# A change to a kernel

A Trainium2 kernel in raw Bass. Each change is traced through the code before it is run; then its result is given, and at the end why.

## The inputs

From the reference program:

~~~python
kernel_name = 'mk_hybrid_d1_jaxref_r8_6f90a3'
~~~

The reference program's inputs, by name, type and shape:

~~~text
L0_attn_a_x: float32 [4, 1024, 128]
L0_attn_a_w_attn: float32 [256, 128]
L0_attn_a_b_attn: float32 [256]
L0_attn_a_w_k2: float32 [128, 128]
L0_attn_a_b_k2: float32 [128]
L0_attn_a_w_proj: float32 [128, 128]
L0_attn_a_b_proj: float32 [128]
L0_attn_b_W_in: float32 [128, 512]
L0_attn_b_conv_w: float32 [256, 1, 4]
L0_attn_b_conv_b: float32 [256]
L0_attn_b_W_x: float32 [256, 96]
L0_attn_b_W_dt: float32 [64, 256]
L0_attn_b_b_dt: float32 [256]
L0_attn_b_A_log: float32 [256, 16]
L0_attn_b_D: float32 [256]
L0_attn_b_W_out: float32 [256, 128]
L0_ffn_sw1: float32 [128, 256]
L0_ffn_sw2: float32 [128, 256]
L0_ffn_sw3: float32 [256, 128]
L0_ffn_ew1: float32 [8, 128, 256]
L0_ffn_ew2: float32 [8, 128, 256]
L0_ffn_ew3: float32 [8, 256, 128]
L0_ffn_rw: float32 [128, 8]
L0_ffn_rb: float32 [8]
~~~

## The kernel

This version passes the check below. Parts that the changes do not touch are left out, as marked.

~~~python
from contextlib import ExitStack
import concourse.bass as bass
from concourse import mybir
ALU = mybir.AluOpType
ACT = mybir.ActivationFunctionType
AX = mybir.AxisListType
F32 = mybir.dt.float32
BF16 = mybir.dt.bfloat16
I32 = mybir.dt.int32
P = 128
B, T, D = 4, 1024, 128
N = B * T
HEADS, HD = 16, 8
GH = 4
GPB = HEADS // GH
GROUPS = B * GPB
BLK = T // P
PARTS = 3
COMBOS = PARTS * PARTS
KROWS = COMBOS * HD
MROW = 96
# ... lines 22 to 24 left out
UNIT = 512
UPT = UNIT // P
ds = bass.ds
class Mem:
    def __init__(self, nc, ctx, stage):
        self.nc, self.ctx, self.stage, self.sems = nc, ctx, stage, []
    def sb(self, name, shape, dt=F32):
        return self.ctx.enter_context(self.nc.sbuf_tensor(f"{self.stage}_{name}", shape, dt))
    def ps(self, name, shape, dt=F32):
        return self.ctx.enter_context(self.nc.psum_tensor(f"{self.stage}_{name}", shape, dt))
    def sem(self, name):
        self.sems.append(self.ctx.enter_context(self.nc.semaphore(f"{self.stage}_{name}")))
        return self.sems[-1]
# ... lines 38 to 43 left out
    def pair(self, name):
        return [self.sem(f"{name}{k}") for k in range(2)]
class Turns:
    def __init__(self, eng, name, strides, room=4, first=0):
        self.eng = eng
        self.kept = {s: eng.alloc_register(f"{name}_turn_x{s}") for s in strides}
        self.scratch = [eng.alloc_register(f"{name}_value{n}") for n in range(room)]
        self.held = {}
        for s, r in self.kept.items():
            eng.reg_mov(r, s * first)
    def step(self):
        self.held = {}
        for s, r in self.kept.items():
            self.eng.reg_add(r, r, s)
    def at(self, stride, c):
        if c == 0:
            return self.kept[stride]
        if (stride, c) in self.held:
            return self.held[stride, c]
        if len(self.held) == len(self.scratch):
            r = self.held.pop(next(iter(self.held)))
        else:
            r = self.scratch[len(self.held)]
        self.held[stride, c] = r
        self.eng.reg_add(r, self.kept[stride], c)
        return r
class Linear:
    def __init__(self, turns, i, a=1, b=0):
        self.turns, self.i, self.a, self.b = turns, i, a, b
    def __mul__(self, n):
        return Linear(self.turns, self.i, self.a * n, self.b * n)
    def __add__(self, n):
        return Linear(self.turns, self.i, self.a, self.b + n)
    def __sub__(self, n):
        return self + -n
def now(v):
    return v.turns.at(v.a, v.b) if isinstance(v, Linear) else v
def constants(nc, m, dram):
    c = {}
    c["ident"] = m.sb("ident", [P, P])
    c["identb"] = m.sb("identb", [P, P], BF16)
    c["mask_rows"] = m.sb("mask_rows", [P, P], BF16)
    c["mask_cols"] = m.sb("mask_cols", [P, P], BF16)
# ... lines 87 to 89 left out
    filled, made, zero_stored = m.sem("filled"), m.sem("made"), m.sem("zero_stored")
    with nc.Block() as block:
        @block.gpsimd
        def _(pool):
# ... lines 94 to 97 left out
            nc.gpsimd.affine_select(out=c["ident"][:], in_=c["ident"][:], compare_op=ALU.not_equal, fill=1.0,
                                    base=0, pattern=[[-1, P]], channel_multiplier=1).then_inc(made, 1)
            nc.gpsimd.affine_select(out=c["identb"][:], in_=c["identb"][:], compare_op=ALU.not_equal, fill=1.0,
                                    base=0, pattern=[[-1, P]], channel_multiplier=1).then_inc(made, 1)
            nc.gpsimd.affine_select(out=c["mask_rows"][:], in_=c["mask_rows"][:], compare_op=ALU.is_ge, fill=MINUS,
                                    base=0, pattern=[[-1, P]], channel_multiplier=1).then_inc(made, 1)
            nc.gpsimd.affine_select(out=c["mask_cols"][:], in_=c["mask_cols"][:], compare_op=ALU.is_ge, fill=MINUS,
                                    base=0, pattern=[[1, P]], channel_multiplier=-1).then_inc(made, 1)
            nc.gpsimd.affine_select(out=c["strict"][:], in_=c["strict"][:], compare_op=ALU.is_gt, fill=0.0,
                                    base=0, pattern=[[0, GH], [1, P]], channel_multiplier=-1).then_inc(made, 1)
            heads = c["same_head"][:].rearrange("p (g h d) -> p g h d", g=GPB, d=HD)
            for d in range(HD):
                nc.gpsimd.affine_select(out=heads, in_=heads, compare_op=ALU.not_equal, fill=1.0, base=-GH * d,
                                        pattern=[[-GH * HD, GPB], [-1, GH], [0, HD]], channel_multiplier=1).then_inc(made, 1)
# ... lines 112 to 118 left out
def project(nc, dram, c, a):
    with ExitStack() as ctx:
# ... lines 121 to 134 left out
        vp = [m.sb(f"vp{k}", [P, UPT, HEADS, HD + 1]) for k in range(2)]
# ... lines 136 to 143 left out
        bias_ready, ones_ready = m.sem("bias_ready"), m.sem("ones_ready")
        veps_ready, passed = m.pair("veps"), m.sem("passed")
# ... lines 146 to 155 left out
        with nc.Block() as block:
# ... lines 157 to 190 left out
            def _(dve):
# ... lines 192 to 216 left out
                def normalise(i, k):
# ... lines 218 to 221 left out
                    for j in range(UPT):
                        nc.vector.tensor_scalar(xn[k][:, j, :], x[k][:, j, :], mv[k][:, j, 0:1], rstd[k][:, j:j + 1],
                                                ALU.subtract, ALU.mult).then_inc(xn_ready[k], 1)
                def split_first(i, k):
# ... lines 226 to 235 left out
                    nc.vector.tensor_tensor(r[k][:], f[k][:], parts[k][:, :, 0, :], ALU.subtract).then_inc(rest1[k], 1)
# ... lines 237 to 239 left out
                with dve.Fori(0, B - 1) as i:
# ... lines 241 to 248 left out
            def _(pe):
                pe.wait_ge(w_loaded, 64)
                for j in range(3):
                    turned = nc.tensor.transpose(psw[:, j * P:(j + 1) * P], wrow[:, j, :], c["ident"][:])
                pe.wait_ge(w_ready, 3)
                for j in range(3):
                    turned = nc.tensor.matmul(psw[:, 3 * P + j:3 * P + j + 1],
                                              bperm[:, j, :],
                                              c["ident"][0:1, 0:1], start=True, stop=True)
                turned.then_inc(w_turned, 1)
                pe.wait_ge(w_ready, 7)
                with pe.Fori(0, B) as i:
                    for k in range(2):
                        pe.wait_ge(xn_ready[k], i * UPT + UPT)
                        pe.wait_ge(xT_ready[k], i)
                        for j in range(UPT):
                            turned = nc.tensor.transpose(psx[k][:, j * P:(j + 1) * P], xn[k][:, j, :], c["ident"][:])
                        turned.then_inc(xT_made[k], 1)
# ... lines 267 to 273 left out
            def _(act):
                act.wait_ge(bias_ready, 3)
                act.wait_ge(ones_ready, 3)
                def turned(i, k):
# ... lines 278 to 281 left out
                    nc.scalar.activation(vp[k][:, :, :, 0:HD].rearrange("p j h d -> p (j h) d"),
                                         xn[k][:].rearrange("p j (h d) -> p (j h) d", d=HD), ACT.Copy).then_inc(vp_ready[k], 1)
# ... lines 284 to 292 left out
                def second_part(i, k):
# ... lines 294 to 297 left out
                    act.dma_start(dram["fT"][:, :, (ds(i * T + k * UNIT, UNIT) if not isinstance(i, int) else slice(i * T + k * UNIT, i * T + (k + 1) * UNIT))].rearrange("q p t -> p q t"),
                                  f[k][:, 2:4, :]).then_inc(f_stored[k], 16)
                turned(0, 0)
                features(0, 0)
                with act.Fori(0, B - 1) as i:
                    for k in range(2):
                        turned(*ahead(i, k))
                        features(*ahead(i, k))
                        second_part(i, k)
                turned(B - 1, 1)
                features(B - 1, 1)
                for k in range(2):
                    second_part(B - 1, k)
                for k in range(2):
                    act.wait_ge(f_stored[k], B * 16)
            @block.gpsimd
            def _(pool):
                for k in range(2):
                    nc.gpsimd.memset(vp[k][:], 1.0).then_inc(ones_ready, 1)
                nc.gpsimd.memset(power[:], -0.5).then_inc(ones_ready, 1)
                pool.wait_ge(ones_ready, 3)
                def rstd_of(i, k):
                    pool.wait_ge(mean[k], i * UPT + UPT)
                    if not isinstance(i, int) or i + k:
                        pool.wait_ge(rstd_ready[1 - k], i + k)
                    pool.wait_ge(xn_ready[k], i * UPT)
                    pool.sem_inc(passed, 1)
                    nc.gpsimd.tensor_scalar(veps[:], mv[k][:, :, 1], EPS, 1.0, ALU.add, ALU.mult).then_inc(veps_ready[k], 1)
                    pool.wait_ge(veps_ready[k], i + 1)
                    nc.gpsimd.tensor_tensor(rstd[k][:], veps[:], power[:], ALU.pow).then_inc(rstd_ready[k], 1)
                def split_last(i, k):
                    pool.wait_ge(part2[k], i + 1)
                    nc.gpsimd.tensor_tensor(parts[k][:, :, 2, :], r[k][:], parts[k][:, :, 1, :], ALU.subtract).then_inc(part3[k], 1)
                for k in range(2):
                    rstd_of(0, k)
                with pool.Fori(0, B - 1) as i:
                    for k in range(2):
                        rstd_of(i + 1, k)
                        split_last(i, k)
                for k in range(2):
                    split_last(B - 1, k)
# ... lines 339 to 609 stand in the diff
def memory(nc, dram, c, a):
    with ExitStack() as ctx:
        m = Mem(nc, ctx, "mem")
        wrow, wT, wpad = m.sb("wrow", [P, P]), m.sb("wT", [P, P]), m.sb("wpad", [P, GPB, P])
        brow, bias2 = m.sb("brow", [P, P]), m.sb("bias2", [P, P])
        qs = [m.sb(f"qs{k}", [KROWS, GH, T], BF16) for k in range(2)]
        ks = [m.sb(f"ks{k}", [KROWS, GH, T], BF16) for k in range(2)]
        yt, vs, e = m.sb("yt", [P, BLK, D]), m.sb("vs", [P, BLK, D]), m.sb("e", [P, BLK, D])
        kaT, qaT, ka = m.sb("kaT", [P, T]), m.sb("qaT", [P, T]), m.sb("ka", [P, BLK, P])
        yT = m.sb("yT", [P, T])
        x, xb, x1 = m.sb("x", [P, BLK, D]), m.sb("xb", [P, BLK, D]), m.sb("x1", [P, BLK, D])
        state = m.sb("state", [P, BLK, HEADS, 32])
        am = [m.sb(f"am{s}", [P, GH, P]) for s in range(2)]
        ymT = m.sb("ymT", [P, GPB, T])
        ps_t, ps_state, ps_p = m.ps("ps_t", [P, T]), m.ps("ps_state", [P, P]), m.ps("ps_p", [P, HALF, P])
        ps_a = [m.ps(f"ps_a{s}", [P, GH, P]) for s in range(2)]
        ps_y = [m.ps(f"ps_y{s}", [P, HALF, P]) for s in range(2)]
        w_loaded, w_turned, w_ready, w_spread, filled = (m.sem(n) for n in ("w_ld", "w_turned", "w_ready", "w_spread", "filled"))
        bias_ready = m.sem("bias_ready")
        y_loaded, v_loaded, ka_loaded, qa_loaded, x_loaded = (m.sem(n) for n in ("y_ld", "v_ld", "ka_ld", "qa_ld", "x_ld"))
        qs_loaded, ks_loaded = m.pair("qs_ld"), m.pair("ks_ld")
        e_ready, ka_turned, ka_ready, y_turned, yT_ready = (m.sem(n) for n in ("e_ready", "ka_turned", "ka_ready", "y_turned", "yT_ready"))
        state_done, state_ready = m.sem("state_done"), m.sem("state_ready")
        a_done, a_ready, y_done, ym_ready = (m.sem(n) for n in ("a_done", "a_ready", "y_done", "ym_ready"))
        p_done, xb_ready, x1_ready, x1_stored, passed = (m.sem(n) for n in ("p_done", "xb_ready", "x1_ready", "x1_st", "passed"))
        split = [dram["parts"][q * PARTS:(q + 1) * PARTS].rearrange("s b (g d h) t -> (b g) s d (h t)", g=GPB, h=GH) for q in (2, 3)]
        yar = dram["yar"].rearrange("(b g) (j p) n -> b g p j n", b=B, p=P)
        def load_stack(sp, i, hg):
            k = hg % 2
            sp.wait_ge(a_done, i * 32 + (hg - 1) * 8 if hg >= 2 else i * 32)
            for s in range(PARTS):
                at = s * PARTS * HD
                sp.dma_start(qs[k][at:at + PARTS * HD],
                             split[0][i * GPB + hg, s].unsqueeze(0).broadcast_to([PARTS, HD, GH * T])).then_inc(qs_loaded[k], 16)
                sp.dma_start(ks[k][at:at + PARTS * HD], split[1][i * GPB + hg]).then_inc(ks_loaded[k], 16)
        def products(i, hg, b):
            t, k = hg * BLK + b, hg % 2
            if b == 0:
                nc.tensor.wait_ge(qs_loaded[k], now(i * (2 * PARTS * 16) + (hg // 2 + 1) * PARTS * 16))
                nc.tensor.wait_ge(ks_loaded[k], now(i * (2 * PARTS * 16) + (hg // 2 + 1) * PARTS * 16))
            nc.tensor.wait_ge(a_ready, now(i * 32 + t - 1) if t else now(i * 32))
            for h in range(GH):
                done = nc.tensor.matmul(ps_a[t % 2][:, h, :], ks[k][:, h, b * P:(b + 1) * P], qs[k][:, h, b * P:(b + 1) * P],
                                        start=True, stop=True)
            done.then_inc(a_done, 1)
        def outputs(i, hg, b):
            t, half = hg * BLK + b, b // HALF
            out = ps_y[half][:, b % HALF, :]
            if b % HALF == 0:
                if hg:
                    nc.tensor.wait_ge(ym_ready, now(i * 8 + hg * 2 - 1 + half))
# ... lines 661 to 667 left out
            for h in range(GH):
                at = (hg * GH + h) * HD
                done = nc.tensor.matmul(out[32 * h:32 * h + HD], e[:, b, at:at + HD], am[t % 2][:, h, :], start=False, stop=True)
            done.then_inc(y_done, 1)
        def add_state(i, b):
# ... lines 673 to 676 left out
            nc.tensor.matmul(ps_state[:], ka[:, b, :], e[:, b, :], start=b == 0, stop=True,
                             skip_group_check=b > 0).then_inc(state_done, 1)
        with nc.Block() as block:
            @block.sync
            def _(sp):
                sp.dma_start(wrow[:], a["w_proj"]).then_inc(w_loaded, 16)
                sp.dma_start(brow[:], a["b_proj"].rearrange("(o n) -> o n", o=1).broadcast_to([P, P])).then_inc(w_loaded, 16)
                with sp.Fori(0, B) as i:
                    sp.wait_ge(ka_turned, i)
                    sp.dma_start(kaT[:], dram["fT"][1, :, ds(i * T, T)]).then_inc(ka_loaded, 16)
                    sp.wait_ge(e_ready, i)
                    sp.sem_inc(passed, 1)
                    sp.dma_start(vs[:], dram["xn"][ds(i * T + 1, T), :].rearrange("(j p) d -> p j d", p=P)).then_inc(v_loaded, 16)
                    sp.wait_ge(y_turned, i)
                    for g in range(GPB):
                        sp.dma_start(yt[:, :, g * GH * HD:(g + 1) * GH * HD], yar[i, g]).then_inc(y_loaded, 16)
                    sp.wait_ge(y_done, i * 32)
                    sp.sem_inc(passed, 1)
                    sp.dma_start(qaT[:], dram["fT"][0, :, ds(i * T, T)]).then_inc(qa_loaded, 16)
                    load_stack(sp, i, 0)
                    load_stack(sp, i, 1)
                    sp.wait_ge(xb_ready, i)
                    sp.dma_start(x[:], a["x"][ds(i * T, T), :].rearrange("(j p) d -> p j d", p=P)).then_inc(x_loaded, 16)
                    load_stack(sp, i, 2)
                    load_stack(sp, i, 3)
            @block.tensor
            def _(pe):
# ... lines 704 to 706 left out
                pe.wait_ge(filled, 2)
                turns = Turns(pe, "mem_pe", MEM_STRIDES)
                with pe.Fori(0, B) as turn:
                    i = Linear(turns, turn)
                    pe.wait_ge(ka_loaded, now(i * 16 + 16))
                    pe.wait_ge(yT_ready, now(i * 1))
                    for b in range(BLK):
# ... lines 714 to 716 left out
                    for t in range(GPB * BLK):
                        products(i, t // BLK, t % BLK)
                        if t < BLK - 1:
                            add_state(i, t)
                        if t == 0:
                            pe.wait_ge(y_loaded, now(i * 64 + 64))
                            for b in range(BLK):
                                done = nc.tensor.transpose(ps_t[:, b * P:(b + 1) * P], yt[:, b, :], c["ident"][:])
                            done.then_inc(y_turned, 1)
                        if t:
                            outputs(i, (t - 1) // BLK, (t - 1) % BLK)
# ... lines 728 to 730 left out
                    for half in range(2):
                        pe.wait_ge(ym_ready, now(i * 8 + 7 + half))
# ... lines 733 to 811 left out
EXPERTS, HIDDEN, TOP = 8, 256, 2
HC = HIDDEN // P
TILES_IN = N // P
SUB = 2
# ... lines 816 to 841 left out
def route(nc, dram, c, a, stage, src, w, w_loaded, count, choice, t):
    with ExitStack() as ctx:
# ... lines 844 to 846 left out
        ones, before = m.sb("ones", [P, P], BF16), m.sb("before", [P, P], BF16)
# ... lines 848 to 854 left out
        index, order = m.sb("index", [P, UPT, EXPERTS], mybir.dt.uint32), m.sb("order", [P, UPT, EXPERTS])
# ... lines 856 to 865 left out
        base = [m.sb(f"base{k}", [P, UPT, D]) for k in range(2)]
# ... lines 867 to 871 left out
        ps_o = m.ps("ps_o", [P, UPT, D])
        s_loaded, ready, passed, counted = m.sem("s_ld"), m.sem("ready"), m.sem("passed"), m.sem("counted")
# ... lines 874 to 1180 left out
def make_table(nc, dve, t, count, choice, step_dve, tabled):
# ... lines 1182 to 1215 left out
    for e in range(1, EXPERTS):
        did(nc.vector.tensor_scalar(moved[:], choice[:], float(e * REGION), jump[:, e:e + 1], ALU.is_ge, ALU.mult))
        last = choice if e == 1 else total
        did(nc.vector.tensor_tensor(total[:], last[:], moved[:], ALU.add))
    nc.vector.tensor_copy(result_row[:], total[:]).then_inc(tabled, 1)
def run_experts(nc, dram, c, stage, w, w_loaded, count, choice, t):
    with ExitStack() as ctx:
# ... lines 1223 to 1234 left out
        ps_o = m.ps("ps_o", [P, SUB, D])
        step, rows_stored = m.sem("step"), m.sem("rows_stored")
# ... lines 1237 to 1242 left out
        def rows_of(i, q):
            at = (i * AHEAD + q) * ROWS
            return slice(at, at + ROWS) if isinstance(i, int) else ds(at, ROWS)
# ... lines 1246 to 1367 left out
        base = [m.sb(f"base{k}", [P, UPT, D]) for k in range(2)]
        y = [m.sb(f"y{k}", [P, TOP, UPT, D]) for k in range(2)]
        half = m.sb("half", [P, UPT, D])
        out = [m.sb(f"out{k}", [P, UPT, D]) for k in range(2)]
        pos_loaded, gate_loaded, half_ready, out_ready, stored = (m.pair(n) for n in ("pos_ld", "gate_ld", "half", "out", "stored"))
        passed = m.sem("passed")
# ... lines 1374 to 1380 left out
                def loads(i, k):
                    sp.wait_ge(gathered[k], i * 128)
                    sp.dma_start(pos[k][:].rearrange("p n j -> p (n j)"), dram["pos"][unit_no(i, k)].rearrange("u p n -> (u p) n")).then_inc(pos_loaded[k], 16)
                    sp.wait_ge(out_ready[k], i * UPT)
                    sp.dma_start(gate[k][:].rearrange("p n j -> p (n j)"), dram["gate"][unit_no(i, k)].rearrange("u p n -> (u p) n")).then_inc(gate_loaded[k], 16)
                    sp.dma_start(base[k][:], unit_of(dram["base"], i, k)).then_inc(gate_loaded[k], 16)
# ... lines 1387 to 1437 left out
def routing_scratch(nc, m, dram, stages):
    for name, shape, dt in (("ex", (ROWS_EX, D), F32), ("ey", (TILES_EX * ROWS, D), F32), ("base", (N, D), F32),
                            ("pos", (2 * B, P, TOP * UPT), I32), ("gate", (2 * B, P, TOP * UPT), F32)):
        dram[name] = nc.dram_tensor(f"{name}_dram", shape, dt).ap()
# ... lines 1442 to 1444 left out
INNER, STATES, TAPS, DT_RANK = 256, 16, 4, 64
CH = INNER // P
BC = 2 * STATES
# ... lines 1448 to 1471 left out
        stack = [m.sb(f"stack{k}", [PARTS * BC, UNIT], BF16) for k in range(2)]
# ... lines 1473 to 1486 left out
        w_loaded, w_ready, filled, passed, a_ready = (m.sem(n) for n in ("w_ld", "w_ready", "filled", "passed", "a_ready"))
# ... lines 1488 to 1756 left out
        last = B - 1
# ... lines 1758 to 1866 left out
def build(nc, x, w_attn, b_attn, w_k2, b_k2, w_proj, b_proj, W_in, conv_w, conv_b, W_x, W_dt, b_dt, A_log, D_skip, W_out,
          sw1, sw2, sw3, ew1, ew2, ew3, rw, rb, y):
    rows = x.rearrange("b t d -> (b t) d")
    def scratch(name, shape, dt=F32):
        return nc.dram_tensor(name, shape, dt).ap()
# ... lines 1872 to 1892 left out
def kernel(**inputs):
# ... lines 1894 to 1899 left out
    for name in _INS:
        a = _np.ascontiguousarray(inputs[name])
        arrays[f"in_{name}_dram"] = a
        args.append(nc.dram_tensor(f"in_{name}_dram", a.shape, _mybir.dt.from_np(a.dtype), kind="ExternalInput").ap())
    for i, (shape, dtype) in enumerate(_OUTS):
        dt = _mybir.dt.from_np(_np.dtype(dtype))
        args.append(nc.dram_tensor(f"out_{i}_dram", shape, dt, kind="ExternalOutput").ap())
# ... lines 1907 to 1909 left out
~~~

## The check

Each version is built for the chip and then run in the instruction-level simulator with its race detector on. The run must end, and the outputs must be finite and agree with the reference within bounds. A version can fail by a data race, a semaphore race, a deadlock, NaN or inf, wrong values, a read of memory that it has not written, or a refusal by the build. The simulator fills memory that was never written with NaN and refuses most reads of bytes that still belong to an earlier tile. The race detector takes semaphore waits and drains, with what follows from them, as order. Queue order serves between TensorE's matmuls and transposes, except in the row-tile case below; on another engine it does not order a compute instruction's write after an earlier compute instruction's read, whatever the distance. It also counts as data races, when nothing orders them, two engines on one PSUM bank and 32-partition quadrant, reads included; two matmuls from different row tiles of one tiling mode into one bank and quadrant; and two Pool instructions in which different Q7 cores both read or both write the same 16 partitions, the cores being counted from each operand's start partition. A wait on an engine's compute instruction covers its earlier compute instructions. Most reads of SBUF or PSUM bytes last written under another tensor's name are refused, padding included.

## Change 1, to the kernel above

~~~diff
--- before.py
+++ after.py
@@ -339,271 +339,362 @@
         m.clear()
 QW = 512
 UNITS = [(0, j) for j in range(4)] + [(1, j) for j in range(8)]
-TILES = [(h, i) for h in range(GH) for i in range(BLK)]
-TPG = len(TILES) + 1
 UPG = len(UNITS)
-ROW_START = 5
-ROW_PACE = 34
-TURN_AT = 10
-STRIDES = sorted({1, 2, 16, 32, UPG, TPG, UPG * GH, PARTS * 16, PARTS * 16})
+STACKS = 4
+RING = 4
+SROWS = KROWS + PARTS
+def rows_of(u):
+    ch, j = UNITS[u]
+    at = max(j * P, ch * QW)
+    return at, (ch + 1) * QW - at
+def on_diagonal(u):
+    return rows_of(u)[0] == UNITS[u][1] * P
+def steps_of(u):
+    return [(u, (0, 1)), (u, (2, 3))] if rows_of(u)[1] > QW // 2 else [(u, (0, 1, 2, 3))]
+STEPS = [s for u in range(UPG) for s in steps_of(u)]
+SPG = len(STEPS)
+ENDS = [max(n for n, s in enumerate(STEPS) if s[0] == u) for u in range(UPG)]
+DIAGONALS = [u for u in range(UPG) if on_diagonal(u)]
+DPG = len(DIAGONALS)
+def row_tiles():
+    out = []
+    for half in range(2):
+        for blk in range(BLK):
+            w = min((blk + 1) * P - half * QW, QW)
+            if w <= 0:
+                continue
+            per = QW // w if QW // w < 3 else GH
+            out += [(blk, half, tuple(range(h, h + per)), w) for h in range(0, GH, per)]
+    return out
+ROWT = row_tiles()
+NROW = len(ROWT)
+TPG = NROW + 1
+PV_LAG = 3
+EARLY = 10
+ROW_STEPS = 12
+TURN_STEP = 13
+ATTN_STRIDES = sorted({4, 8, 16, 4 * TPG, 4 * SPG, 4 * UPG, 4 * DPG, 64})
+def rows_at(s):
+    late = NROW - EARLY
+    here, there = [], []
+    for n in range(EARLY, NROW):
+        if (n - EARLY) * ROW_STEPS // late == s:
+            here.append(n)
+    for n in range(EARLY):
+        if TURN_STEP + n * (SPG - TURN_STEP) // EARLY == s:
+            there.append(n)
+    return here, there
 def attention(nc, dram, c):
     with ExitStack() as ctx:
         m = Mem(nc, ctx, "attn")
-        qs = [m.sb(f"qs{k}", [P, GH, T], BF16) for k in range(2)]
-        ks = [m.sb(f"ks{k}", [P, GH, T], BF16) for k in range(2)]
+        qs = [m.sb(f"qs{k}", [SROWS, GH, T], BF16) for k in range(STACKS)]
+        ks = [m.sb(f"ks{k}", [SROWS, GH, T], BF16) for k in range(STACKS)]
+        ones = m.sb("ones", [PARTS, GH * T], BF16)
         vc = [m.sb(f"vc{k}", [P, BLK, GH * (HD + 1)]) for k in range(2)]
         vw = [m.sb(f"vw{k}", [P, BLK, GH, 32]) for k in range(2)]
-        nm = m.sb("nm", [P, GH * BLK])
+        nm = m.sb("nm", [P, GH, BLK])
+        nm1 = m.sb("nm1", [P, GH, BLK // 2])
         nrest = m.sb("nrest", [P, GH * BLK])
         nparts = m.sb("nparts", [P, PARTS, GH * BLK], BF16)
         nrows = m.sb("nrows", [PARTS * GH * BLK, P], BF16)
-        prob = [m.sb(f"prob{s}", [P, GH, QW]) for s in range(2)]
+        prob = [m.sb(f"prob{s}", [P, GH, QW]) for s in range(RING)]
         o = [m.sb(f"o{ch}", [P, QW]) for ch in range(2)]
         rec = [m.sb(f"rec{ch}", [P, UPT * GH]) for ch in range(2)]
         y = [m.sb(f"y{ch}", [P, UPT, GH, HD]) for ch in range(2)]
-        ps_rows = [m.ps(f"ps_rows{s}", [P, T]) for s in range(2)]
-        ps_cols = [m.ps(f"ps_cols{s}", [P, QW]) for s in range(2)]
+        ps_rows = [m.ps(f"ps_rows{s}", [P, QW]) for s in range(2)]
+        ps_cols = [m.ps(f"ps_cols{s}", [P, 2, QW]) for s in range(2)]
         ps_o = [m.ps(f"ps_o{ch}", [P, QW]) for ch in range(2)]
-        filled, passed = m.sem("filled"), m.sem("passed")
-        q_loaded, k_loaded, v_loaded, v_wide = (m.pair(n) for n in ("q_ld", "k_ld", "v_ld", "v_wide"))
-        rows_done, rows_free = m.pair("rows_done"), m.pair("rows_free")
-        split_a, split_b, split_c, split_d = (m.pair(n) for n in ("split_a", "split_b", "split_c", "split_d"))
-        max_stored = m.pair("max_st")
-        cols_done, prob_done, pv_done = m.pair("cols_done"), m.pair("prob_done"), m.pair("pv_done")
+        filled, ones_stored = m.sem("filled"), m.sem("ones_st")
+        q_loaded, k_loaded = ([m.sem(f"{n}{k}") for k in range(STACKS)] for n in ("q_ld", "k_ld"))
+        v_loaded, v_wide = m.pair("v_ld"), m.sem("v_wide")
+        rows_done, rows_free = m.sem("rows_done"), m.sem("rows_free")
+        joined, split_a, split_b, split_c, split_d = (m.sem(n) for n in ("joined", "split_a", "split_b", "split_c", "split_d"))
+        max_stored = m.sem("max_st")
+        cols_done, prob_done, masked, pv_done = (m.sem(n) for n in ("cols_done", "prob_done", "masked", "pv_done"))
         o_ready, turned, rec_ready, y_ready, y_stored = (m.pair(n) for n in ("o_ready", "turned", "rec", "y_ready", "y_st"))
         vp = dram["vp"].rearrange("(b j p) (g n) -> b g p j n", b=B, p=P, n=GH * (HD + 1))
         split = [dram["parts"][q * PARTS:(q + 1) * PARTS].rearrange("s b (g d h) t -> (b g) s d (h t)", g=GPB, h=GH) for q in range(2)]
         yar = dram["yar"].rearrange("g (c j p) n -> g c p j n", c=2, p=P)
-        def load(sp, i, k):
-            sp.wait_ge(cols_done[k], i * UPG * GH)
+        def load_stack(sp, g, k):
             for s in range(PARTS):
                 at = s * PARTS * HD
+                sp.dma_start(ks[k][at:at + PARTS * HD], split[1][g]).then_inc(k_loaded[k], 16)
                 sp.dma_start(qs[k][at:at + PARTS * HD],
-                             split[0][i * 2 + k, s].unsqueeze(0).broadcast_to([PARTS, HD, GH * T])).then_inc(q_loaded[k], 16)
-                sp.dma_start(ks[k][at:at + PARTS * HD], split[1][i * 2 + k]).then_inc(k_loaded[k], 16)
-            sp.wait_ge(v_wide[k], i)
-            sp.dma_start(vc[k][:], vp[i // 2, (i % 2) * 2 + k]).then_inc(v_loaded[k], 16)
-        def store_max(sp, i, k):
-            sp.wait_ge(rows_free[k], (i + 1) * TPG)
-            sp.dma_start(qs[k][MROW:MROW + PARTS].rearrange("s h (j t) -> s (h j) t", t=P), nrows[:]).then_inc(max_stored[k], 16)
-        def store_y(sp, i, k, ch):
-            sp.wait_ge(y_ready[ch], i * 2 + k + 1)
-            sp.dma_start(yar[i * 2 + k, ch], y[ch][:].rearrange("p j h d -> p j (h d)")).then_inc(y_stored[ch], 16)
-        def row_tile(i, k, n):
-            pe = nc.tensor
+                             split[0][g, s].unsqueeze(0).broadcast_to([PARTS, HD, GH * T])).then_inc(q_loaded[k], 16)
+        def store_max(sp, g, k):
+            sp.wait_ge(rows_free, now(g * TPG + TPG))
+            sp.dma_start(qs[k][KROWS:SROWS].rearrange("s h (j t) -> s (h j) t", t=P), nrows[:]).then_inc(max_stored, 16)
+        def store_y(sp, g, at, ch):
+            sp.wait_ge(y_ready[ch], now(g + 1))
+            sp.dma_start(yar[at, ch], y[ch][:].rearrange("p j h d -> p j (h d)")).then_inc(y_stored[ch], 16)
+        def row_tile(g, k, n, loads):
             if n == 0:
-                pe.wait_ge(q_loaded[k], now((i + 1) * PARTS * 16))
-                pe.wait_ge(k_loaded[k], now((i + 1) * PARTS * 16))
-                pe.wait_ge(rows_free[1 - k], now((i + k) * TPG))
-            if n >= 2:
-                pe.wait_ge(rows_free[k], now(i * TPG + n - 1))
-            h, blk = TILES[n]
-            out = ps_rows[n % 2]
-            for at in range(0, (blk + 1) * P, QW):
-                to = min(at + QW, (blk + 1) * P)
-                last = to == (blk + 1) * P
-                done = nc.tensor.matmul(out[:, at:to], qs[k][0:KROWS, h, blk * P:(blk + 1) * P], ks[k][0:KROWS, h, at:to],
-                                        start=True, stop=not last)
-            done = nc.tensor.matmul(out[:, blk * P:(blk + 1) * P], c["identb"][:], c["mask_rows"][:], start=False, stop=True)
-            done.then_inc(rows_done[k], 1)
-        def turn_max(i, k):
-            nc.tensor.wait_ge(split_d[k], now(i + 1))
-            nc.tensor.wait_ge(rows_free[k], now(i * TPG + TPG - 1))
-            nc.tensor.transpose(turned_max, nparts[:].rearrange("p s n -> p (s n)"), c["identb"][:]).then_inc(rows_done[k], 1)
-        def rows_of(ch, j):
-            at = max(j * P, ch * QW)
-            return at, (ch + 1) * QW - at
-        def col_tile(i, k, u, h):
+                nc.tensor.wait_ge(q_loaded[k], now(loads * (PARTS * 16)))
+                nc.tensor.wait_ge(k_loaded[k], now(loads * (PARTS * 16)))
+            if not isinstance(g, int) or g * TPG + n >= 2:
+                nc.tensor.wait_ge(rows_free, now(g * TPG + (n - 1)))
+            blk, half, heads, w = ROWT[n]
+            out = ps_rows[(k + n) % 2]
+            plain = blk * P >= half * QW + w
+            for x, h in enumerate(heads):
+                done = nc.tensor.matmul(out[:, x * w:(x + 1) * w], qs[k][0:KROWS, h, blk * P:(blk + 1) * P],
+                                        ks[k][0:KROWS, h, half * QW:half * QW + w], start=x == 0,
+                                        stop=plain, skip_group_check=True)
+            if not plain:
+                for x, h in enumerate(heads):
+                    done = nc.tensor.matmul(out[:, (x + 1) * w - P:(x + 1) * w], c["identb"][:], c["mask_rows"][:],
+                                            start=False, stop=True, skip_group_check=True)
+            done.then_inc(rows_done, 1)
+        def turn_max(g, k):
+            nc.tensor.wait_ge(split_d, now(g + 1))
+            nc.tensor.wait_ge(rows_free, now(g * TPG + (NROW - 1)))
+            nc.tensor.transpose(turned_max(k), nparts[:].rearrange("p s n -> p (s n)"), c["identb"][:]).then_inc(rows_done, 1)
+        def turned_max(k):
+            return ps_rows[(k + NROW) % 2][:].bitcast(BF16)[0:PARTS * GH * BLK, 0:P]
+        def col_step(g, k, s):
+            u, heads = STEPS[s]
+            j = UNITS[u][1]
+            at, w = rows_of(u)
+            if s == 0:
+                nc.tensor.wait_ge(max_stored, now(g * 16 + 16))
+            if not isinstance(g, int) or g * SPG + s >= 2:
+                nc.tensor.wait_ge(prob_done, now(g * SPG + (s - 1)))
+            out = ps_cols[s % 2][:].rearrange("p b (x q) -> p (b x) q", x=len(heads) // 2)
+            for x, h in enumerate(heads):
+                done = nc.tensor.matmul(out[:, x, 0:w], ks[k][:, h, j * P:(j + 1) * P], qs[k][:, h, at:at + w],
+                                        start=True, stop=True, skip_group_check=True)
+            done.then_inc(cols_done, 1)
+        def weighted(g, k, u):
             ch, j = UNITS[u]
-            at, w = rows_of(ch, j)
-            q = u * GH + h
-            if q == 0:
-                nc.tensor.wait_ge(max_stored[k], now((i + 1) * 16))
-                nc.tensor.wait_ge(prob_done[1 - k], now((i + k) * UPG * GH))
-            if q >= 2:
-                nc.tensor.wait_ge(prob_done[k], now(i * UPG * GH + q - 1))
-            diagonal = at == j * P
-            out = ps_cols[q % 2]
-            done = nc.tensor.matmul(out[:, 0:w], ks[k][0:MROW + PARTS, h, j * P:(j + 1) * P],
-                                    qs[k][0:MROW + PARTS, h, at:at + w], start=True, stop=not diagonal)
-            if diagonal:
-                done = nc.tensor.matmul(out[:, 0:P], c["identb"][:], c["mask_cols"][:], start=False, stop=True)
-            done.then_inc(cols_done[k], 1)
-        def weighted(i, k, u):
-            ch, j = UNITS[u]
-            at, w = rows_of(ch, j)
+            at, w = rows_of(u)
             if u == 0:
-                nc.tensor.wait_ge(v_wide[k], now(i + 1))
+                nc.tensor.wait_ge(v_wide, now(g + 1))
             if j == 0:
-                nc.tensor.wait_ge(y_ready[ch], now(i * 2 + k))
-            nc.tensor.wait_ge(prob_done[k], now(i * UPG * GH + (u + 1) * GH))
+                nc.tensor.wait_ge(y_ready[ch], now(g * 1))
+            if u in DIAGONALS:
+                nc.tensor.wait_ge(masked, now(g * DPG + (DIAGONALS.index(u) + 1)))
+            else:
+                nc.tensor.wait_ge(prob_done, now(g * SPG + (ENDS[u] + 1)))
             last = (ch, j + 1) not in UNITS
             for h in range(GH):
-                done = nc.tensor.matmul(ps_o[ch][32 * h:32 * h + 32, at - ch * QW:at - ch * QW + w], vw[k][:, j, h, :],
-                                        prob[u % 2][:, h, 0:w], start=j == 0, stop=last)
-            done.then_inc(pv_done[k], 1)
-        def turn(i, k, ch):
-            nc.tensor.wait_ge(o_ready[ch], now(i * 2 + k + 1))
+                done = nc.tensor.matmul(ps_o[ch][32 * h:32 * h + 32, at - ch * QW:at - ch * QW + w], vw[k % 2][:, j, h, :],
+                                        prob[u % RING][:, h, 0:w], start=j == 0, stop=last)
+            done.then_inc(pv_done, 1)
+        def turn_o(g, ch):
+            nc.tensor.wait_ge(o_ready[ch], now(g + 1))
             for b in range(UPT):
                 done = nc.tensor.transpose(ps_o[ch][:, b * P:(b + 1) * P], o[ch][:, b * P:(b + 1) * P], c["ident"][:])
             done.then_inc(turned[ch], 1)
-        def max_tile(i, k, n):
+        def max_tile(g, k, n):
             if n == 0:
-                nc.vector.wait_ge(split_d[1 - k], now(i + k))
-            nc.vector.wait_ge(rows_done[k], now(i * TPG + n + 1))
-            h, blk = TILES[n]
-            nc.vector.tensor_reduce(nm[:, n:n + 1], ps_rows[n % 2][:, 0:(blk + 1) * P], AX.X, ALU.max,
-                                    negate=True).then_inc(rows_free[k], 1)
-        def split_max(dve, i, k):
-            dve.wait_ge(rows_free[k], now(i * TPG + TPG - 1))
-            nc.vector.tensor_copy(nparts[:, 0, :], nm[:]).then_inc(split_a[k], 1)
-            dve.wait_ge(split_a[k], now(i + 1))
-            nc.vector.tensor_tensor(nrest[:], nm[:], nparts[:, 0, :], ALU.subtract).then_inc(split_b[k], 1)
-            dve.wait_ge(split_b[k], now(i + 1))
-            nc.vector.tensor_copy(nparts[:, 1, :], nrest[:]).then_inc(split_c[k], 1)
-            dve.wait_ge(split_c[k], now(i + 1))
-            nc.vector.tensor_tensor(nparts[:, 2, :], nrest[:], nparts[:, 1, :], ALU.subtract).then_inc(split_d[k], 1)
-        def keep_max(dve, i, k):
-            dve.wait_ge(rows_done[k], now((i + 1) * TPG))
-            dve.wait_ge(max_stored[1 - k], now((i + k) * 16))
-            nc.vector.tensor_copy(nrows[:], turned_max).then_inc(rows_free[k], 1)
-        def divide(dve, i, k, ch):
+                nc.vector.wait_ge(split_d, now(g * 1))
+            nc.vector.wait_ge(rows_done, now(g * TPG + (n + 1)))
+            blk, half, heads, w = ROWT[n]
+            to = nm[:, heads[0]:heads[-1] + 1, blk] if half == 0 else nm1[:, heads[0]:heads[-1] + 1, blk - BLK // 2]
+            nc.vector.tensor_reduce(to, ps_rows[(k + n) % 2][:, 0:len(heads) * w].rearrange("p (h w) -> p h w", w=w),
+                                    AX.X, ALU.max, negate=True).then_inc(rows_free, 1)
+        def split_max(dve, g):
+            flat = nm[:].rearrange("p h j -> p (h j)")
+            dve.wait_ge(rows_free, now(g * TPG + NROW))
+            nc.vector.tensor_tensor(nm[:, :, BLK // 2:], nm[:, :, BLK // 2:], nm1[:], ALU.min).then_inc(joined, 1)
+            dve.wait_ge(joined, now(g + 1))
+            nc.vector.tensor_copy(nparts[:, 0, :], flat).then_inc(split_a, 1)
+            dve.wait_ge(split_a, now(g + 1))
+            nc.vector.tensor_tensor(nrest[:], flat, nparts[:, 0, :], ALU.subtract).then_inc(split_b, 1)
+            dve.wait_ge(split_b, now(g + 1))
+            nc.vector.tensor_copy(nparts[:, 1, :], nrest[:]).then_inc(split_c, 1)
+            dve.wait_ge(split_c, now(g + 1))
+            nc.vector.tensor_tensor(nparts[:, 2, :], nrest[:], nparts[:, 1, :], ALU.subtract).then_inc(split_d, 1)
+        def keep_max(dve, g, k):
+            dve.wait_ge(rows_done, now(g * TPG + TPG))
+            dve.wait_ge(max_stored, now(g * 16))
+            nc.vector.tensor_copy(nrows[:], turned_max(k)).then_inc(rows_free, 1)
+        def divide(dve, g, ch):
             by_row = ps_o[ch][:].rearrange("p (n d) -> p n d", d=32)
-            dve.wait_ge(turned[ch], now(i * 2 + k + 1))
+            dve.wait_ge(turned[ch], now(g + 1))
             nc.vector.reciprocal(rec[ch][:], by_row[:, :, HD]).then_inc(rec_ready[ch], 1)
-            dve.wait_ge(rec_ready[ch], now(i * 2 + k + 1))
-            dve.wait_ge(y_stored[ch], now((i * 2 + k) * 16))
+            dve.wait_ge(rec_ready[ch], now(g + 1))
+            dve.wait_ge(y_stored[ch], now(g * 16))
             nc.vector.tensor_tensor(y[ch][:].rearrange("p j h d -> p (j h) d"), by_row[:, :, 0:HD],
                                     rec[ch][:].unsqueeze(2).broadcast_to([P, UPT * GH, HD]), ALU.mult).then_inc(y_ready[ch], 1)
-        def pe_group(i, k, more):
-            ni, nk = (i, 1) if k == 0 else (i + 1, 0)
-            n = 0
-            for u in range(UPG):
-                for h in range(GH):
-                    col_tile(i, k, u, h)
-                    q = u * GH + h
-                    while more and n < len(TILES) and n * ROW_PACE <= (q - ROW_START) * len(TILES):
-                        row_tile(ni, nk, n)
-                        n += 1
-                if u > 0:
-                    weighted(i, k, u - 1)
-                if u == 6:
-                    turn(i, k, 0)
-                if more and u == TURN_AT:
-                    turn_max(ni, nk)
-            weighted(i, k, UPG - 1)
-            turn(i, k, 1)
-        def dve_group(dve, i, k, more):
-            ni, nk = (i, 1) if k == 0 else (i + 1, 0)
-            n = 0
-            for u in range(UPG):
-                for h in range(GH):
-                    q = u * GH + h
-                    while more and n < len(TILES) and n * ROW_PACE <= (q - ROW_START) * len(TILES):
-                        max_tile(ni, nk, n)
-                        n += 1
-                        if n == len(TILES):
-                            split_max(dve, ni, nk)
-                if u == 6:
-                    divide(dve, i, k, 0)
-                if more and u == TURN_AT:
-                    keep_max(dve, ni, nk)
-            divide(dve, i, k, 1)
-        def act_group(act, i, k):
-            for u in range(UPG):
-                ch, j = UNITS[u]
-                w = rows_of(ch, j)[1]
-                if u < 2:
-                    act.wait_ge(pv_done[1 - k], now((i + k) * UPG))
-                else:
-                    act.wait_ge(pv_done[k], now(i * UPG + u - 1))
-                for h in range(GH):
-                    act.wait_ge(cols_done[k], now(i * UPG * GH + u * GH + h + 1))
-                    nc.scalar.activation(prob[u % 2][:, h, 0:w], ps_cols[(u * GH + h) % 2][:, 0:w], ACT.Exp).then_inc(prob_done[k], 1)
-                if u == 5:
-                    keep_o(act, i, k, 0)
-            keep_o(act, i, k, 1)
-        def keep_o(act, i, k, ch):
-            act.wait_ge(pv_done[k], now(i * UPG + (4 if ch == 0 else UPG)))
-            act.wait_ge(turned[ch], now(i * 2 + k))
+        late = [u for u in range(UPG) if ENDS[u] + PV_LAG >= SPG]
+        keep_at = (ENDS[UPG - 1] + PV_LAG - SPG + 2, ENDS[3] + PV_LAG + 1)
+        turn_at = (keep_at[0] + 1, keep_at[1] + 1)
+        def pe_group(g, k, loads, prev, nxt, nxt2):
+            for s in range(SPG):
+                col_step(g, k, s)
+                here, there = rows_at(s)
+                if nxt:
+                    for n in here:
+                        row_tile(g + 1, (k + 1) % STACKS, n, loads(1))
+                if nxt and s == TURN_STEP:
+                    turn_max(g + 1, (k + 1) % STACKS)
+                if nxt2:
+                    for n in there:
+                        row_tile(g + 2, (k + 2) % STACKS, n, loads(2))
+                for u in range(UPG):
+                    if ENDS[u] + PV_LAG == s:
+                        weighted(g, k, u)
+                    if prev and ENDS[u] + PV_LAG == s + SPG:
+                        weighted(g - 1, (k - 1) % STACKS, u)
+                if prev and s == turn_at[0]:
+                    turn_o(g - 1, 1)
+                if s == turn_at[1]:
+                    turn_o(g, 0)
+        def dve_group(dve, g, k, prev, nxt, nxt2):
+            for s in range(SPG):
+                here, there = rows_at(s)
+                if nxt:
+                    for n in here:
+                        max_tile(g + 1, (k + 1) % STACKS, n)
+                if nxt and s == ROW_STEPS - 1:
+                    split_max(dve, g + 1)
+                if nxt and s == TURN_STEP:
+                    keep_max(dve, g + 1, (k + 1) % STACKS)
+                if nxt2:
+                    for n in there:
+                        max_tile(g + 2, (k + 2) % STACKS, n)
+                if prev and s == turn_at[0] + 1:
+                    divide(dve, g - 1, 1)
+                if s == turn_at[1] + 1:
+                    divide(dve, g, 0)
+        def act_group(act, g, k, prev):
+            for s in range(SPG):
+                u, heads = STEPS[s]
+                w = rows_of(u)[1]
+                if heads[0] == 0 and (not isinstance(g, int) or g * UPG + u >= RING):
+                    act.wait_ge(pv_done, now(g * UPG + (u - RING + 1)))
+                act.wait_ge(cols_done, now(g * SPG + (s + 1)))
+                nc.scalar.activation(prob[u % RING][:, heads[0]:heads[-1] + 1, 0:w],
+                                     ps_cols[s % 2][:].rearrange("p b (x q) -> p (b x) q", x=len(heads) // 2)[:, :, 0:w],
+                                     ACT.Exp).then_inc(prob_done, 1)
+                if prev and s == keep_at[0]:
+                    keep_o(act, g - 1, 1)
+                if s == keep_at[1]:
+                    keep_o(act, g, 0)
+        def keep_o(act, g, ch):
+            act.wait_ge(pv_done, now(g * UPG + (4 if ch == 0 else UPG)))
+            act.wait_ge(turned[ch], now(g * 1))
             nc.scalar.activation(o[ch][:], ps_o[ch][:], ACT.Copy).then_inc(o_ready[ch], 1)
-        def sp_group(sp, i, k, more, load_more):
-            ni, nk = (i, 1) if k == 0 else (i + 1, 0)
-            store_y(sp, i, k, 0)
-            if more:
-                store_max(sp, ni, nk)
-            if load_more:
-                load(sp, i + 1, k)
-            store_y(sp, i, k, 1)
-        turned_max = ps_rows[0][:].bitcast(BF16)[0:PARTS * GH * BLK, 0:P]
-        last = GROUPS // 2 - 1
+        def widen(pool, g, k, loads):
+            pool.wait_ge(v_loaded[k % 2], now(loads * 16))
+            if not isinstance(g, int) or g >= 2:
+                pool.wait_ge(pv_done, now((g - 1) * UPG))
+            nc.gpsimd.tensor_copy(vw[k % 2][:, :, :, 0:HD + 1].rearrange("p j h n -> p (j h) n"),
+                                  vc[k % 2][:].rearrange("p j (h n) -> p (j h) n", h=GH)).then_inc(v_wide, 1)
+        def pool_group(pool, g, k, nxt, loads):
+            for d, u in enumerate(DIAGONALS):
+                pool.wait_ge(prob_done, now(g * SPG + (ENDS[u] + 1)))
+                nc.gpsimd.affine_select(out=prob[u % RING][:, :, 0:P], in_=prob[u % RING][:, :, 0:P], compare_op=ALU.is_ge, fill=0.0,
+                                        base=0, pattern=[[0, GH], [1, P]], channel_multiplier=-1).then_inc(masked, 1)
+                if nxt and d == DPG // 2 - 1:
+                    widen(pool, g + 1, (k + 1) % STACKS, loads)
+        def sp_group(sp, g, at, k, prev, nxt, stack, v):
+            if stack:
+                sp.wait_ge(cols_done, now(g * SPG))
+                load_stack(sp, at + 3, (k + 3) % STACKS)
+            if v is not None:
+                sp.wait_ge(v_wide, now(g + 1))
+                sp.dma_start(vc[k % 2][:], v).then_inc(v_loaded[k % 2], 16)
+            if prev:
+                store_y(sp, g - 1, at - 1, 1)
+            store_y(sp, g, at, 0)
+            if nxt:
+                store_max(sp, g + 1, (k + 1) % STACKS)
+        rounds = (GROUPS - 4) // 4
         with nc.Block() as block:
             @block.sync
             def _(sp):
-                sp.wait_ge(filled, 8)
-                load(sp, 0, 0)
-                load(sp, 0, 1)
+                load_stack(sp, 0, 0)
+                for k in range(2):
+                    sp.dma_start(vc[k][:], vp[0, k]).then_inc(v_loaded[k], 16)
+                load_stack(sp, 1, 1)
+                sp.wait_ge(filled, 1)
+                for k in range(STACKS):
+                    sp.dma_start(ks[k][KROWS:SROWS].rearrange("s h t -> s (h t)"), ones[:]).then_inc(ones_stored, 16)
+                load_stack(sp, 2, 2)
                 store_max(sp, 0, 0)
-                with sp.Fori(0, last) as i:
-                    for k in range(2):
-                        sp_group(sp, i, k, True, True)
-                for k in range(2):
-                    sp_group(sp, last, k, k == 0, False)
+                sp_group(sp, 0, 0, 0, False, True, True, vp[0, 2])
+                turns = Turns(sp, "attn_sp", ATTN_STRIDES)
+                with sp.Fori(0, rounds) as turn:
+                    for k in range(4):
+                        g = Linear(turns, turn) * 4 + (k + 1)
+                        sp_group(sp, g, turn * 4 + (k + 1), (k + 1) % 4, True, True, True,
+                                 vp[turn + (k + 3) // 4, (k + 3) % 4])
+                    turns.step()
+                for g in range(GROUPS - 3, GROUPS):
+                    last = g + 1 == GROUPS
+                    sp_group(sp, g, g, g % 4, True, not last, False,
+                             vp[(g + 2) // 4, (g + 2) % 4] if g + 2 < GROUPS else None)
+                store_y(sp, GROUPS - 1, GROUPS - 1, 1)
                 for ch in range(2):
                     sp.wait_ge(y_stored[ch], GROUPS * 16)
             @block.tensor
             def _(pe):
-                pe.wait_ge(filled, 8)
-                for n in range(len(TILES)):
-                    row_tile(0, 0, n)
+                for n in range(NROW):
+                    row_tile(0, 0, n, 1)
                 turn_max(0, 0)
-                turns = Turns(pe, "attn_pe", STRIDES)
-                with pe.Fori(0, last) as turn:
+                for n in range(EARLY):
+                    row_tile(1, 1, n, 1)
+                pe.wait_ge(ones_stored, STACKS * 16)
+                pe_group(0, 0, lambda by: 1, False, True, True)
+                turns = Turns(pe, "attn_pe", ATTN_STRIDES)
+                with pe.Fori(0, rounds) as turn:
                     i = Linear(turns, turn)
-                    for k in range(2):
-                        pe_group(i, k, True)
+                    for k in range(4):
+                        pe_group(i * 4 + (k + 1), (k + 1) % 4, lambda by: i + ((k + 1 + by) // 4 + 1), True, True, True)
                     turns.step()
-                for k in range(2):
-                    pe_group(last, k, k == 0)
+                for g in range(GROUPS - 3, GROUPS):
+                    pe_group(g, g % 4, lambda by: (g + by) // 4 + 1, True, g + 1 < GROUPS, g + 2 < GROUPS)
+                for u in late:
+                    weighted(GROUPS - 1, (GROUPS - 1) % 4, u)
+                turn_o(GROUPS - 1, 1)
             @block.vector
             def _(dve):
-                for k in range(2):
-                    nc.vector.memset(qs[k][P // 2:P], 0.0).then_inc(filled, 1)
-                    nc.vector.memset(ks[k][P // 2:P], 0.0).then_inc(filled, 1)
-                    nc.vector.memset(vw[k][:], 0.0).then_inc(filled, 1)
-                dve.wait_ge(filled, 6)
-                for k in range(2):
-                    nc.vector.memset(ks[k][MROW:P], 1.0).then_inc(filled, 1)
-                for n in range(len(TILES)):
+                nc.vector.memset(ones[:], 1.0).then_inc(filled, 1)
+                for n in range(NROW):
                     max_tile(0, 0, n)
-                split_max(dve, 0, 0)
+                split_max(dve, 0)
                 keep_max(dve, 0, 0)
-                turns = Turns(dve, "attn_dve", STRIDES)
-                with dve.Fori(0, last) as turn:
+                for n in range(EARLY):
+                    max_tile(1, 1, n)
+                dve_group(dve, 0, 0, False, True, True)
+                turns = Turns(dve, "attn_dve", ATTN_STRIDES)
+                with dve.Fori(0, rounds) as turn:
                     i = Linear(turns, turn)
-                    for k in range(2):
-                        dve_group(dve, i, k, True)
+                    for k in range(4):
+                        dve_group(dve, i * 4 + (k + 1), (k + 1) % 4, True, True, True)
                     turns.step()
-                for k in range(2):
-                    dve_group(dve, last, k, k == 0)
+                for g in range(GROUPS - 3, GROUPS):
+                    dve_group(dve, g, g % 4, True, g + 1 < GROUPS, g + 2 < GROUPS)
+                divide(dve, GROUPS - 1, 1)
             @block.scalar
             def _(act):
-                turns = Turns(act, "attn_act", STRIDES)
-                with act.Fori(0, last + 1) as turn:
+                act_group(act, 0, 0, False)
+                turns = Turns(act, "attn_act", ATTN_STRIDES)
+                with act.Fori(0, rounds) as turn:
                     i = Linear(turns, turn)
-                    for k in range(2):
-                        act_group(act, i, k)
+                    for k in range(4):
+                        act_group(act, i * 4 + (k + 1), (k + 1) % 4, True)
                     turns.step()
+                for g in range(GROUPS - 3, GROUPS):
+                    act_group(act, g, g % 4, True)
+                keep_o(act, GROUPS - 1, 1)
             @block.gpsimd
             def _(pool):
-                pool.wait_ge(filled, 8)
-                with pool.Fori(0, last + 1) as i:
-                    for k in range(2):
-                        pool.wait_ge(v_loaded[k], i * 16 + 16)
-                        pool.wait_ge(pv_done[k], i * UPG)
-                        pool.sem_inc(passed, 1)
-                        nc.gpsimd.tensor_copy(vw[k][:, :, :, 0:HD + 1].rearrange("p j h n -> p (j h) n"),
-                                              vc[k][:].rearrange("p j (h n) -> p (j h) n", h=GH)).then_inc(v_wide[k], 1)
+                for k in range(2):
+                    nc.gpsimd.memset(vw[k][:], 0.0).then_inc(filled, 1)
+                pool.wait_ge(filled, 3)
+                widen(pool, 0, 0, 1)
+                pool_group(pool, 0, 0, True, 1)
+                turns = Turns(pool, "attn_pool", ATTN_STRIDES)
+                with pool.Fori(0, rounds) as turn:
+                    i = Linear(turns, turn)
+                    for k in range(4):
+                        pool_group(pool, i * 4 + (k + 1), (k + 1) % 4, True, i * 2 + ((k + 2) // 2 + 1))
+                    turns.step()
+                for g in range(GROUPS - 3, GROUPS):
+                    pool_group(pool, g, g % 4, g + 1 < GROUPS, (g + 1) // 2 + 1)
         m.clear()
 HALF = BLK // 2
 MEM_STRIDES = sorted({1, 2, 7, 8, 16, 32, 64, 2 * PARTS * 16, 2 * PARTS * 16})
~~~

### Trace

1. The diff, in order.
- Constants: units become 20 steps per group (`STEPS`, `SPG`), row tiles become packed (`ROWT`), and `STACKS`, `RING`, `SROWS` and `ATTN_STRIDES` are new.
- Buffers: four `qs`/`ks` stacks of 75 rows, new `ones` and `nm1`, four `prob`. `ps_rows` takes 2 banks, `ps_cols` 4, `ps_o` 2.
- Semaphores: most pairs become single, and `masked`, `joined` and `ones_stored` are new. `filled` stays.
- Helpers: `load_stack`, `store_max`, `row_tile`, `col_step`, `weighted`, `max_tile`, `split_max`, `widen`, `pool_group`, `sp_group`.
- Block bodies: group 0, a `Fori` of `rounds` with four groups each, then groups 13 to 15. The memsets of `qs` and `ks` go. `ones` is filled by Vector, `vw` by Pool.

2. Constants by hand. GROUPS is 16, so `rounds` is 3: group 0, groups 1..12, groups 13..15. `row_tiles` gives half 0 1+2+4+4+16 = 27 tiles and half 1 1+2+4+4 = 11, so NROW = 38 and TPG = 39. Units u0, u1 and u4..u9 are wider than 256 and take two steps, so SPG = 20 and ENDS = 1,3,4,5,7,9,11,13,15,17,18,19. DPG = 8, `keep_at` = (4, 9), `turn_at` = (5, 10).

3. Do the register strides exist? The products use 4 (`g`), 156 (`g * TPG`), 80 (`g * SPG`), 48 (`g * UPG` and `loads * (PARTS * 16)`), 32 (`g * DPG`, and Pool's `i * 2` times 16) and 64 (`g * 16`). `ATTN_STRIDES` holds {4, 8, 16, 32, 48, 64, 80, 156}. No lookup misses.

4. Space. PSUM is 2 + 4 + 2 = 8 banks, exactly full. In SBUF the stacks take 8 × 8 KiB, `prob` 32 KiB, `ones` 8 KiB, `vw` 8 KiB, and the rest is small: about 120 KiB plus constants, well below the roughly 208 KiB that the Trainium skill's SBUF page gives as usable.

5. Row tiles. The buffer is `(k + n) % 2`. The global index 39g + n has the same parity, because 39 is odd and k = g mod 4. The wait `rows_free >= g*TPG + n-1` covers index −2, the previous user. `turn_max` is index 38 and waits for 37 entries, which again covers its buffer. Could the packed heads lose data? `start=x == 0` clears the bank's bits once. By the PSUM page of the Trainium skill, later matmuls overwrite where bits are clear, and the mask matmuls then add on set bits. The sums are right.

6. Maxima. `max_tile` n = 0 waits for `split_d >= g`, so `nm` and `nm1` are free. `joined` takes the min of negated maxima, which is the max of both halves. `keep_max` waits for `max_stored >= 16g`, so `nrows` is free. `store_max` writes rows 72..74 of a slot last read by group g−3, and `cols_done` was already waited on by SP. Closed.

7. Columns and the ring. `col_step` s waits for `prob_done >= 20g + s-1`, so banks of step s−2 are drained. ACT at unit u needs `pv_done >= 12g + u-3`. Unit 4 (step 6) needs u0, issued at PE step 4; unit 2 of a later group (step 4) needs the earlier u10, issued at step 1; unit 3 (step 5) needs u11 at step 2; unit 11 (step 19) needs u7 at step 16. Every producer precedes its consumer, so there is no cycle.

8. Masking. ACT now exponentiates the unmasked diagonal, and Pool's `affine_select` sets entries with q < p to 0.0 by selection, so large values there are discarded. `weighted` on a diagonal waits for `masked`, which follows `prob_done`. ACT reuses the slot only after `pv_done`. Ordered.

9. Output path. `keep_o(g, 0)` at ACT step 9 needs u3, issued at PE step 8; `turn_o(g, 0)` is at PE step 10 and `divide` at Vector step 11. For channel 1, u4 at PE step 10 waits for `y_ready[1] >= g`, met by Vector step 6 after PE step 5. No cycle.

10. Loads. `load_stack(g+3)` goes to the slot of g−1 after `cols_done >= 20g`. PE waits for 48 × (g//4 + 1), and `i + ((k + 1 + by) // 4 + 1)` equals that. `widen` for g+1 waits for 16 × ((g+1)//2 + 1) and for `pv_done >= 12g`. `vc` is reloaded after `v_wide >= g+1`. All agree.

11. The `ones` rows. Vector runs `nc.vector.memset(ones[:], 1.0).then_inc(filled, 1)`. Pool runs, twice, `nc.gpsimd.memset(vw[k][:], 0.0).then_inc(filled, 1)`, with no wait before it. SP runs `sp.wait_ge(filled, 1)` and then four DMAs reading `ones[:]` into `ks[k][KROWS:SROWS]`. Which increment meets the 1? Either Vector's or Pool's first can. Nothing orders Pool's memset after Vector's, since both stand at the start of their streams. Only a wait for 3 proves that all have completed; Pool itself uses that with `pool.wait_ge(filled, 3)`, and the removed code waited for the full 8.

12. Does another line shield the SP read? The `load_stack` and `vc` DMAs issued earlier by SP involve neither Vector nor Pool. PE's `ones_stored >= 64` comes later and proves only that the DMAs ended. So with Pool first (0 to 1 from `vw0`), SP reads `ones` while Vector may still be writing it. The memset of `ones` covers 4096 elements per partition and that of `vw[0]` 1024 fp32 elements, so Pool finishing first is plausible. The same fault can therefore also appear as an unordered read of `ones`, or as a read of unwritten bytes.

13. Other shared counters. `rows_free`, `split_*` and `joined` are raised by Vector only, `prob_done` by ACT only, `masked` and `v_wide` by Pool only, and `cols_done`, `pv_done` and `rows_done` by PE only. `ones_stored` is waited on at its full 64. Successive DMAs on each `q_loaded[k]` are waited on as whole loads. `filled` alone has two producers and a partial wait.

14. Weighing. The rest of the pipeline closes. The partial wait on `filled` is ambiguous on every schedule, because unordered increments from two engines can meet it. The data race on `ones` follows from it and depends on timing. The forecast is a semaphore race reported at SP's wait for `filled` to reach 1.

Verdict before the run: it fails with a semaphore race (chance of passing: 6 in 100).

### Result

The version failed with a semaphore race.

~~~text
SemaphoreRace: SP (I-729) waits for semaphore $161 attn_filled >= 1, which can be met by Pool (I-5096) (incremented it to 1) and also by DVE (I-3463) (incremented it to 3): on hardware the wait may pass after either.
~~~

## Why change 1 failed

Another version passed the same check. Against the failing version (the hunks that bear on the fault; 3 others are left out):

~~~diff
--- before.py
+++ after.py
@@ -404,7 +404,7 @@
         ps_rows = [m.ps(f"ps_rows{s}", [P, QW]) for s in range(2)]
         ps_cols = [m.ps(f"ps_cols{s}", [P, 2, QW]) for s in range(2)]
         ps_o = [m.ps(f"ps_o{ch}", [P, QW]) for ch in range(2)]
-        filled, ones_stored = m.sem("filled"), m.sem("ones_st")
+        filled, passed, ones_ready, ones_stored = (m.sem(n) for n in ("filled", "passed", "ones_ready", "ones_st"))
         q_loaded, k_loaded = ([m.sem(f"{n}{k}") for k in range(STACKS)] for n in ("q_ld", "k_ld"))
         v_loaded, v_wide = m.pair("v_ld"), m.sem("v_wide")
         rows_done, rows_free = m.sem("rows_done"), m.sem("rows_free")
@@ -609,7 +614,7 @@
                 for k in range(2):
                     sp.dma_start(vc[k][:], vp[0, k]).then_inc(v_loaded[k], 16)
                 load_stack(sp, 1, 1)
-                sp.wait_ge(filled, 1)
+                sp.wait_ge(ones_ready, 1)
                 for k in range(STACKS):
                     sp.dma_start(ks[k][KROWS:SROWS].rearrange("s h t -> s (h t)"), ones[:]).then_inc(ones_stored, 16)
                 load_stack(sp, 2, 2)
@@ -651,7 +656,7 @@
                 turn_o(GROUPS - 1, 1)
             @block.vector
             def _(dve):
-                nc.vector.memset(ones[:], 1.0).then_inc(filled, 1)
+                nc.vector.memset(ones[:], 1.0).then_inc(ones_ready, 1)
                 for n in range(NROW):
                     max_tile(0, 0, n)
                 split_max(dve, 0)
@@ -684,7 +689,7 @@
             def _(pool):
                 for k in range(2):
                     nc.gpsimd.memset(vw[k][:], 0.0).then_inc(filled, 1)
-                pool.wait_ge(filled, 3)
+                pool.wait_ge(filled, 2)
                 widen(pool, 0, 0, 1)
                 pool_group(pool, 0, 0, True, 1)
                 turns = Turns(pool, "attn_pool", ATTN_STRIDES)
~~~

SP runs `sp.wait_ge(filled, 1)` and then issues four DMAs that read `ones[:]` into `ks[k][KROWS:SROWS]`. Three increments reach `filled`: Vector's `nc.vector.memset(ones[:], 1.0).then_inc(filled, 1)` and two from Pool's `nc.gpsimd.memset(vw[k][:], 0.0).then_inc(filled, 1)`. Nothing orders the two engines, so the value 1 does not say which memset finished.

In the reported run Pool raised it to 1 and DVE raised it to 3, after both Pool memsets. The rule is in the message: a wait is refused when it can be met by one engine's increment and also by another's with nothing ordering the two, since it may then pass after either. The removed code waited for all eight increments.

The repair gives Vector its own semaphore. The hunks are the one declaring `ones_ready`, the one with `sp.wait_ge(ones_ready, 1)`, the one with `.then_inc(ones_ready, 1)`, and the one where Pool waits for its own two, `pool.wait_ge(filled, 2)`. This cures the fault, because the wait can now be met only by the producer of `ones`.

A chip could be harmed too. The Trainium skill says the engines run in parallel and synchronise only through semaphores, so SP could copy `ones` before it is filled. Those rows multiply the stored negated maxima in `col_step`, so the scores could be wrong (not run).

The first hunk also declares `passed`; the lines that use it are not in the hunks shown, so what they change cannot be judged here.

The trace in hindsight. The forecast was right, and by the reported cause. Step 11 decided it: two unordered producers of `filled`, and a wait for 1 out of 3. Step 12 called Pool finishing first plausible; the message settles it for this run, with Pool at 1 and DVE at 3. Its further reading, that SP may read `ones` unfilled, follows from the same wait, and the passing version removes it.

Recounted: NROW 27 + 11 = 38, TPG 39, SPG 20, DPG 8, `keep_at` (4, 9), `turn_at` (5, 10), strides, and 8 PSUM banks. The result does not test steps 5 to 10. The other version passed, but three of its hunks are not printed and may touch the lines of those steps, so its pass does not confirm them for the failing version. Only the size of the constants in step 4 rests in part on left-out lines.

To carry over. When a change moves setup fills onto two engines that share one counting semaphore, check every wait below the full total: with increments of 1, as here, unless each increment it leaves out is ordered after the wait or after the increments it counts, it names no producer. That buffer's own semaphore or the full count cures it.
